# A change to a kernel

A Trainium2 kernel in raw Bass. Each change is traced through the code before it is run; then its result is given, and at the end why.

## The inputs

The reference program's inputs, by name, type and shape:

~~~text
L0_attn_x: float32 [2, 1024, 256]
L0_attn_W_in: float32 [1344, 256]
L0_attn_conv_w: float32 [768, 4]
L0_attn_dt_bias: float32 [64]
L0_attn_A_log: float32 [64]
L0_attn_D: float32 [64]
L0_attn_norm_w: float32 [512]
L0_attn_W_out: float32 [256, 512]
L0_ffn_w_gate: float32 [256, 8]
L0_ffn_w_gate_up: float32 [8, 256, 256]
L0_ffn_w_down: float32 [8, 128, 256]
L0_ffn_w_sh_gate_up: float32 [256, 1024]
L0_ffn_w_sh_down: float32 [512, 256]
L1_attn_w_qkv: float32 [768, 256]
L1_attn_b_qkv: float32 [768]
L1_attn_w_out: float32 [256, 256]
L1_attn_b_out: float32 [256]
L1_ffn_w1: float32 [1024, 256]
L1_ffn_b1: float32 [1024]
L1_ffn_w2: float32 [256, 1024]
L1_ffn_b2: float32 [256]
L2_attn_ln_scale: float32 [256]
L2_attn_ln_bias: float32 [256]
L2_attn_mix_k: float32 [256]
L2_attn_mix_v: float32 [256]
L2_attn_mix_r: float32 [256]
L2_attn_time_first: float32 [256]
L2_attn_time_decay: float32 [256]
L2_attn_Wk: float32 [256, 256]
L2_attn_Wv: float32 [256, 256]
L2_attn_Wr: float32 [256, 256]
L2_attn_Wo: float32 [256, 256]
L2_ffn_wq_gate: int32 [704, 256]
L2_ffn_s_gate: float32 [704]
L2_ffn_wq_up: int32 [704, 256]
L2_ffn_s_up: float32 [704]
L2_ffn_wq_down: int32 [256, 704]
L2_ffn_s_down: float32 [256]
L3_attn_ln1_g: float32 [256]
L3_attn_ln1_b: float32 [256]
L3_attn_ln2_g: float32 [256]
L3_attn_ln2_b: float32 [256]
L3_attn_tm_g: float32 [256]
L3_attn_tm_b: float32 [256]
L3_attn_time_decay: float32 [256]
L3_attn_time_first: float32 [256]
L3_attn_Wk: float32 [256, 256]
L3_attn_Wv: float32 [256, 256]
L3_attn_Wr: float32 [256, 256]
L3_attn_Wo: float32 [256, 256]
L3_attn_bo: float32 [256]
L3_attn_cm_g: float32 [256]
L3_attn_cm_b: float32 [256]
L3_attn_Wck: float32 [256, 1024]
L3_attn_Wcv: float32 [1024, 256]
L3_attn_Wcr: float32 [256, 256]
L3_ffn_router_weight: float32 [8, 256]
L3_ffn_router_bias: float32 [8]
L3_ffn_gate_up_proj: float32 [8, 256, 512]
L3_ffn_gate_up_proj_bias: float32 [8, 512]
L3_ffn_down_proj: float32 [8, 256, 256]
L3_ffn_down_proj_bias: float32 [8, 256]
~~~

## The kernel

This version passes the check below. Parts that the changes do not touch are left out, as marked.

~~~python
from contextlib import ExitStack
import concourse.bass as bass
from concourse import mybir
from concourse.alu_op_type import AluOpType as ALU
F32 = mybir.dt.float32
BF16 = mybir.dt.bfloat16
I32 = mybir.dt.int32
U32 = mybir.dt.uint32
ACT = mybir.ActivationFunctionType
AX = mybir.AxisListType
P = 128
BATCH, SEQ, DIM = 2, 1024, 256
TOKENS = BATCH * SEQ
TILES = TOKENS // P
GROUP = 512
GT = GROUP // P
HALVES = SEQ // GROUP
DK = DIM // P
HID, HEADS, HEAD_P, STATE, CONV_K = 512, 64, 8, 128, 4
# ... lines 20 to 22 left out
N_EXP = 8
SHARED = 4
L0_UNITS = SHARED + N_EXP
COLS = [("conv_w", CONV_BLK * CONV_K), ("D", Z_BLK), ("norm_w", Z_BLK), ("b_qkv", 6), ("b1", 8),
# ... lines 27 to 34 left out
    at, found = 0, {}
# ... lines 36 to 41 left out
L0_ROW_AT, N_L0_ROWS = offsets(L0_ROWS)
# ... lines 43 to 47 left out
class Event:
    def __init__(self, sem, per, credit=0, base=0):
        self.sem, self.per, self.credit, self.base = sem, per, credit, base
    def grant(self, eng):
        eng.sem_inc(self.sem, self.credit)
    def done(self, trip, n=None):
        n = self.per - 1 if n is None else n
        return self.base + self.credit + trip * self.per + n + 1
    def room(self, trip, n=0):
        return self.base + trip * self.per + n + 1
# ... lines 58 to 63 left out
    def wait_filled(self, eng, trip, n):
        eng.wait_ge(self.filled.sem, self.filled.done(trip, n))
# ... lines 66 to 70 left out
def layer0(nc, mem, ctx, io):
    sb, ps, sem = mem.scoped(ctx, "l0")
    BLK = 32
    NB = P // BLK
    PIECES, PH = 4, HEADS // 4
    x, ident, ones = mem.x, mem.ident, mem.ones
    col, row = mem.col, mem.l0_row
    w = mem.l0
    before = sb("before", [P, 1, P])
    after = sb("after", [P, P])
    lower = mem.lower
    exp_a = sb("exp_a", [P, HEADS])
    stats = sb("stats", [P, TILES, 6])
    moments = sb("moments", [P, TILES, 2])
    rstd = sb("rstd", [P, TILES])
    xn = sb("xn", [P, GT, DIM])
    xnT = sb("xnT", [P, DK, GROUP])
# ... lines 88 to 105 left out
    xp = sb("xp", [P, HEADS, 32])
# ... lines 107 to 121 left out
    flat = e[:, :, :, :].rearrange("p a h i -> p (a h i)")
# ... lines 123 to 139 left out
    y_b = Bank(sem, "l0_y_bank", 1 + NCH)
    tok_b = Bank(sem, "l0_tok_bank", 1 + 2 * NCH)
# ... lines 142 to 149 stand in the diff
    pre_ready = Event(sem("l0_pre_ready"), CONV_BLK)
    z_ready = Event(sem("l0_z_ready"), Z_BLK)
# ... lines 152 to 179 left out
    expa_ready = Event(sem("l0_expa_ready"), 1)
# ... lines 181 to 194 left out
    SOFT_AT = 1
    SUMS_AT = 4
# ... lines 197 to 202 stand in the diff
            sp.wait_ge(lc_out, 16 * (g + 1))
            for c in range(NCH):
                n = g * NCH + c
                if n > 0:
                    sp.wait_ge(e_ready.sem, e_ready.done(0, n * PIECES - 1))
                for q in range(NB):
                    rows = lc_d[g, c].rearrange("(q n) -> q n", q=NB)[q:q + 1, :].broadcast_to([BLK, BLK * HEADS])
# ... lines 210 to 216 stand in the diff
        sp.dma_start(l1.w2, io["w2T"].rearrange("(k p) n -> p k n", p=P)).then_inc(l1.sem, 16)
    @block.tensor
    def _(pe):
        def mm(out, lhsT, rhs, start=True, stop=True, **kw):
            return nc.tensor.matmul(out, lhsT, rhs, start=start, stop=stop, **kw)
        def down(g, n):
            u, tiles = down_job(n)
# ... lines 224 to 241 left out
        pe.wait_ge(mem.const_ready, mem.n_const)
        pe.wait_ge(mask_ready.sem, 1)
        with pe.Fori(0, BATCH) as b:
            with pe.Fori(0, HALVES) as half:
                g = b * HALVES + half
                pe.wait_ge(xn_ready.sem, xn_ready.done(g))
                for k, bk in ((0, gate_b), (1, up_b)):
                    bk.wait_room(pe, g, 0)
                    for t in range(GT):
                        last = nc.tensor.transpose(bank[4 + k][:, t * P:(t + 1) * P],
                                                   xn[:, t, k * P:(k + 1) * P], ident[:, :])
# ... lines 253 to 259 stand in the diff
                    for k in range(DK):
                        xt = xnT[:, k, t * P:(t + 1) * P]
                        mm(bank[7][:, 8 * t:8 * t + 8], xt, w.router[:, k, :], k == 0, k == DK - 1)
# ... lines 263 to 275 left out
                pe.wait_ge(w.ffn_sem, 16 * 4)
                for u in range(L0_UNITS):
                    if u >= SHARED:
                        down(g, u - SHARED)
                    if u == SUMS_AT:
# ... lines 281 to 292 left out
                        mm(bank[1][:, 0:256], ones[:, 0:P], a_all).then_inc(off_b.filled.sem, 1)
# ... lines 294 to 306 left out
                def b_and_cb(c):
# ... lines 308 to 311 left out
                    for q in range(NB):
                        part = slice(c * P + q * BLK, c * P + (q + 1) * BLK)
# ... lines 314 to 371 left out
    def _(act):
        act.wait_ge(mem.l0_row_ready, 16)
        nc.scalar.activation(exp_a[:, :], row("A_log"), ACT.Exp).then_inc(expa_ready.sem, 1)
        with act.Fori(0, BATCH) as b:
            with act.Fori(0, HALVES) as half:
# ... lines 377 to 440 left out
                def exps(c, k):
                    n = c * PIECES + k
                    part = bc[:, :, k * PH:(k + 1) * PH]
# ... lines 444 to 455 left out
                for c in range(NCH):
# ... lines 457 to 466 left out
                        place(c + 1)
                        exps(c + 1, PIECES - 1)
# ... lines 469 to 474 stand in the diff
        nc.gpsimd.memset(until[:, :, :], 1.0)
        nc.gpsimd.memset(older[:, :, :], 1.0)
        pool.drain()
        nc.gpsimd.affine_select(out=before[:, 0, :], in_=before[:, 0, :], compare_op=ALU.is_ge, fill=0.0,
                                base=0, pattern=[[1, P]], channel_multiplier=-1)
        nc.gpsimd.affine_select(out=after[:, :], in_=after[:, :], compare_op=ALU.is_gt, fill=0.0,
                                base=0, pattern=[[-1, P]], channel_multiplier=1)
        nc.gpsimd.affine_select(out=within[:, :, :], in_=within[:, :, :], compare_op=ALU.is_ge, fill=0.0,
                                base=0, pattern=[[BLK, NB], [1, BLK]], channel_multiplier=-1)
        nc.gpsimd.affine_select(out=until[:, :, :], in_=until[:, :, :], compare_op=ALU.is_gt, fill=0.0,
                                base=0, pattern=[[0, NB - 1], [-1, P]], channel_multiplier=1)
        nc.gpsimd.affine_select(out=older[:, :, :], in_=older[:, :, :], compare_op=ALU.is_gt, fill=0.0,
                                base=0, pattern=[[BLK, NB], [0, BLK]], channel_multiplier=-1)
        pool.drain()
        nc.gpsimd.affine_select(out=within[:, :, :], in_=within[:, :, :], compare_op=ALU.is_ge, fill=0.0,
                                base=0, pattern=[[-BLK, NB], [0, BLK]], channel_multiplier=1)
# ... lines 491 to 498 stand in the diff
            nc.gpsimd.tensor_scalar(w.out[:, k, :], w.out[:, k, :], col("norm_w", k), None, ALU.mult)
        pool.drain().then_inc(wn_ready.sem, 1)
        with pool.Fori(0, BATCH) as b:
            with pool.Fori(0, HALVES) as half:
                g = b * HALVES + half
                def out_scale(c):
                    pool.wait_ge(ssq_ready.sem, ssq_ready.done(g, c))
                    nc.gpsimd.tensor_tensor(yr[:, 1:2], yr[:, 0:1], mem.neg_half[:, 0:1], ALU.pow).then_inc(
                        yr_ready.sem, 1)
                def differences(c):
                    pool.wait_ge(bc_landed, 16 * NB * (g * NCH + c + 1))
                    for k in range(PIECES):
                        heads = slice(k * PH, (k + 1) * PH)
                        nc.gpsimd.tensor_tensor(bc[:, :, heads], bc[:, :, heads], spread(lc[:, c, heads], 1, BLK),
                                                ALU.subtract).then_inc(dd_ready.sem, 1)
# ... lines 514 to 541 left out
    def _(dve):
        def down_add(g, n):
            u, tiles = down_job(n)
# ... lines 545 to 562 left out
                                           op0=ALU.mult, op1=ALU.add).then_inc(misc_b.freed.sem, 1)
        for bk in (gate_b, up_b, yd_b, off_b, y_b, tok_b, down_b, misc_b):
# ... lines 565 to 597 stand in the diff
                                                   rstd[:, bass.ds(at, 1)], ALU.subtract, ALU.mult)
                last.then_inc(xn_ready.sem, 1)
# ... lines 600 to 765 left out
    def wait_filled(self, eng, trip, job):
        b, n = self.place[job]
        eng.wait_ge(self.filled[b].sem, self.filled[b].done(trip, n))
    def free(self, last, job):
        last.then_inc(self.freed[self.place[job][0]].sem, 1)
HB_TILES = SEQ // P
FFN_BLK = 8
BIT_EPS = 1e-8
def layer1(nc, mem, ctx, io):
    sb, ps, sem = mem.scoped(ctx, "l1")
    x, ident, ones, col, row, w = mem.x, mem.ident, mem.ones, mem.col, mem.row, mem.l1
    stats = sb("stats", [P, TILES, 6])
    moments = sb("moments", [P, TILES, 2])
    rstd = sb("rstd", [P, TILES])
    xn = sb("xn", [P, GT, DIM])
    xnT = sb("xnT", [P, DK, SEQ])
# ... lines 782 to 795 left out
    thr = sb("thr", [P, 2, 2])
    below = pT[:, :, :, :].rearrange("p s a n -> p (s a n)")
    banks = ps("l1_banks", [P, 8, GROUP])
    order = []
    at = 0
    for hf in range(HALVES):
# ... lines 802 to 810 left out
    for qt in range(HB_TILES):
        if qt + 1 < HB_TILES:
            order += score_jobs(qt + 1)
        order += [(("t", qt, i), 4 + i) for i in range(2)]
        if qt > 0:
# ... lines 816 to 823 stand in the diff
    bias_added = Event(sem("l1_bias_added"), HALVES)
    q_ready = Event(sem("l1_q_ready"), DK * HALVES)
    v_ready = Event(sem("l1_v_ready"), 2 * HALVES)
    h_ready = Event(sem("l1_h_ready"), FFN_BLK * HALVES)
    nmax_ready = Event(sem("l1_nmax_ready"), HB_TILES)
    prob_ready = Event(sem("l1_prob_ready"), HB_TILES)
    pT_dve = Event(sem("l1_pT_dve"), HB_TILES)
    pT_act = Event(sem("l1_pT_act"), HB_TILES)
    products = sem("l1_products")
    folded = sem("l1_folded")
    weight_sum = sem("l1_weight_sum")
    weight_mean = sem("l1_weight_mean")
    ternary = sem("l1_ternary")
    block = ctx.enter_context(nc.Block())
    @block.sync
    def _(sp):
        mem.load_l2(sp, io)
    @block.tensor
    def _(pe):
# ... lines 843 to 851 left out
        pe.wait_ge(mem.col_ready, 16)
        for m in range(DK):
            for o in range(DK):
                mm(banks[:, 3, m:m + 1], w.qkv[:, DK + o, m * P:(m + 1) * P], col("b_qkv", o), o == 0, o == DK - 1)
        for o in range(DK):
            last = mm(banks[:, 4, 0:DIM], col("b_qkv", 2 * DK + o).broadcast_to([P, P]), w.out[:, o, :],
                      o == 0, o == DK - 1)
        last.then_inc(products, 1)
# ... lines 860 to 866 stand in the diff
                pe.wait_ge(xn_ready.sem, xn_ready.done(b, hf))
# ... lines 868 to 870 left out
                        last = nc.tensor.transpose(jobs.bank(("xnT", hf, k))[:, t * P:(t + 1) * P],
                                                   xn[:, t, k * P:(k + 1) * P], ident[:, :])
# ... lines 873 to 881 left out
                for t in range(GT // 2):
                    jobs.wait_room(pe, b, ("v", hf, t))
                    for i in range(2):
                        for k in range(DK):
                            at = at0 + (2 * t + i) * P
# ... lines 887 to 892 stand in the diff
                        last = mm(jobs.bank(("f", hf, f)), w.w1[:, k, f * P:(f + 1) * P],
# ... lines 894 to 937 left out
    def _(act):
        act.wait_ge(w.sem, 16 * 4)
        for i, part in enumerate((w.w1, w.w2)):
# ... lines 941 to 944 left out
        with act.Fori(0, BATCH) as b:
# ... lines 946 to 948 left out
                nc.scalar.activation(xnT[:, 1, half], jobs.bank(("xnT", hf, 1)), ACT.Copy).then_inc(xnT_act.sem, 1)
# ... lines 950 to 980 left out
                    turn(qt - 1)
# ... lines 982 to 989 stand in the diff
        pool.wait_ge(folded, 1)
        nc.gpsimd.tensor_tensor(bias_row[:, :], bias_row[:, :], v_bias[:, :], ALU.add)
        pool.drain()
        with pool.Fori(0, BATCH) as b:
            for hf in range(HALVES):
                pool.wait_ge(xn_ready.sem, xn_ready.done(b, hf))
                xg = x[:, bass.ds(b * HB_TILES + hf * GT, GT), :]
                nc.gpsimd.tensor_tensor(xg, xg, spread(bias_row[:, :], 1, GT), ALU.add).then_inc(bias_added.sem, 1)
        w2 = mem.l2
        pool.wait_ge(w2.sem, 16 * 8)
        for part in (w2.gate, w2.up):
            nc.gpsimd.tensor_scalar(part, part.bitcast(I32), ZERO_POINT, None, ALU.subtract)
        downs = [w2.down[0:rows, lo:hi, :] for lo, hi, rows in (
            (0, Q_BLK - 1, P), (Q_BLK - 1, Q_BLK, q_rows(Q_BLK - 1)))]
        for d in downs:
            nc.gpsimd.tensor_scalar(d, d.bitcast(I32), ZERO_POINT, None, ALU.subtract)
        pool.drain()
        for d in downs:
            nc.gpsimd.tensor_tensor(d, d, spread(row("s_down"), 1, d.shape[1])[0:d.shape[0]], ALU.mult)
# ... lines 1009 to 1063 stand in the diff
                    xt = x[:, bass.ds(t0 + 2 * t, 2), :]
                    last = nc.vector.tensor_tensor(xt, xt, jobs.bank(("d", hf, t)).rearrange(
# ... lines 1066 to 1103 left out
def layer2(nc, mem, ctx, io):
    sb, ps, sem = mem.scoped(ctx, "l2")
    x, ident, ones, col, row, w = mem.x, mem.ident, mem.ones, mem.col, mem.row, mem.l2
    stats = sb("stats", [P, TILES, 6])
    moments = sb("moments", [P, TILES, 2])
    rstd = sb("rstd", [P, TILES])
    moments2 = sb("moments2", [P, GT, 2])
    rstd2 = sb("rstd2", [P, GT])
    xn = sb("xn", [P, GT, DIM])
    xnT = sb("xnT", [P, DK, GROUP])
    x2T = sb("x2T", [P, DK, 1 + GROUP])
    keep = sb("keep", [P, 3, DK])
    part = sb("part", [P, DK, GROUP])
# ... lines 1117 to 1134 left out
    ORDER = ["xnT", 0, 1, "x2T", 2, "k", "v", "r", 3, 4, 5, "down", "o"]
    names = []
    for part_ in ORDER:
        if isinstance(part_, int):
            names += [("g", part_), ("u", part_)]
# ... lines 1140 to 1147 stand in the diff
    xT_dve = Event(sem("l2_xT_dve"), 2)
    xT_act = Event(sem("l2_xT_act"), 2)
# ... lines 1150 to 1159 left out
    block = ctx.enter_context(nc.Block())
    @block.sync
    def _(sp):
        mem.load_l3a(sp, io)
        mem.load_l3b(sp, io)
        sp.wait_ge(mem.zeros_ready, 1)
        sp.dma_start(mem.slots_in.rearrange("(n p) d -> p n d", p=P),
                     spread(mem.zeros[:, :], 1, MOE_TILES)).then_inc(mem.cleared, 16)
    @block.tensor
    def _(pe):
# ... lines 1170 to 1179 left out
        with pe.Fori(0, BATCH) as b:
            with pe.Fori(0, HALVES) as half:
# ... lines 1182 to 1198 left out
                pe.wait_ge(xn_ready.sem, xn_ready.done(g, 0))
# ... lines 1200 to 1204 left out
                pe.wait_ge(xn_ready.sem, xn_ready.done(g, 1))
# ... lines 1206 to 1213 left out
                for t in range(GT // 2):
                    jobs.wait_room(pe, g, ("down", t))
# ... lines 1216 to 1232 left out
    def _(act):
        act.wait_ge(mem.col_ready, 16)
        nc.scalar.activation(wdec[:, :], mem.cols[:, COL_AT["time_decay"]:COL_AT["time_decay"] + DK],
                             ACT.Exp).then_inc(decay_exp, 1)
        with act.Fori(0, BATCH) as b:
            with act.Fori(0, HALVES) as half:
                g = b * HALVES + half
                def silu(u):
                    rows = q_rows(u)
                    jobs.wait_filled(act, g, ("g", u))
                    act.wait_ge(h_ready.sem, h_ready.room(g, u))
                    nc.scalar.activation(sg[0:rows, u % 2, :], jobs.bank(("g", u))[0:rows, :], ACT.Silu,
                                         scale=col("s_gate", u)[0:rows, :]).then_inc(silu_ready.sem, 1)
                    jobs.free(act.drain(), ("g", u))
                jobs.wait_filled(act, g, ("xnT", 1))
                nc.scalar.activation(xnT[:, 1, :], jobs.bank(("xnT", 1)), ACT.Copy).then_inc(xT_act.sem, 1)
                jobs.free(act.drain(), ("xnT", 1))
                silu(0)
                silu(1)
                jobs.wait_filled(act, g, ("x2T", 1))
                act.wait_ge(reset_done.sem, reset_done.done(b))
                nc.scalar.activation(x2T[:, 1, 1:], jobs.bank(("x2T", 1)), ACT.Identity, bias=col("ln_bias", 1),
                                     scale=col("ln_scale", 1)).then_inc(xT_act.sem, 1)
                jobs.free(act.drain(), ("x2T", 1))
                silu(2)
                for name, dst in (("k", kk), ("v", vv)):
                    for n in range(DK):
                        jobs.wait_filled(act, g, (name, n))
                        nc.scalar.activation(dst[:, n, :], jobs.bank((name, n)), ACT.Copy).then_inc(kvr_ready.sem, 1)
                        jobs.free(act.drain(), (name, n))
                for n in range(DK):
                    jobs.wait_filled(act, g, ("r", n))
                    nc.scalar.activation(rr[:, n, :], jobs.bank(("r", n)), ACT.Sigmoid).then_inc(kvr_ready.sem, 1)
                    jobs.free(act.drain(), ("r", n))
                for n, buf in enumerate((c1, c2, e2, e1)):
                    act.wait_ge(arg_ready.sem, arg_ready.done(g, n))
                    nc.scalar.activation(buf[:, :, :], buf[:, :, :], ACT.Exp).then_inc(exp_ready.sem, 1)
                for u in range(3, Q_BLK):
                    silu(u)
# ... lines 1272 to 1279 stand in the diff
                pool.wait_ge(moments2_ready.sem, moments2_ready.done(g))
                nc.gpsimd.tensor_tensor(rstd2[:, :], moments2[:, :, 1], mem.neg_half[:, 0:GT], ALU.pow).then_inc(
                    rstd2_ready.sem, 1)
                xg = x[:, bass.ds(g * GT, GT), :]
                nc.gpsimd.tensor_tensor(xg, xg, xn[:, :, :], ALU.add).then_inc(skip_added.sem, 1)
    @block.vector
    def _(dve):
# ... lines 1287 to 1304 stand in the diff
        with dve.Fori(0, BATCH) as b:
            nc.vector.memset(x2T[:, :, 0:1], 0.0)
# ... lines 1307 to 1310 left out
            with dve.Fori(0, HALVES) as half:
# ... lines 1312 to 1320 left out
                def add(name):
                    for t in range(GT // 2):
                        jobs.wait_filled(dve, g, (name, t))
                        xt = x[:, bass.ds(g * GT + 2 * t, 2), :]
                        last = nc.vector.tensor_tensor(xt, xt, jobs.bank((name, t)).rearrange(
# ... lines 1326 to 1331 stand in the diff
                                                   rstd[:, bass.ds(at, 1)], ALU.subtract, ALU.mult)
                last.then_inc(xn_ready.sem, 1)
                dve.drain()
                for t in range(GT):
                    nc.vector.bn_stats(stats[:, t, :], xn[:, t, :])
# ... lines 1337 to 1343 left out
                nc.vector.tensor_copy(xnT[:, 0, :], jobs.bank(("xnT", 0))).then_inc(xT_dve.sem, 1)
# ... lines 1345 to 1349 left out
                last.then_inc(xn_ready.sem, 1)
# ... lines 1351 to 1381 left out
                nc.vector.tensor_tensor(c2[:, :, :], kk[:, :, :], pmax[:, :, 1:], ALU.subtract).then_inc(
# ... lines 1383 to 1391 left out
                nc.vector.tensor_tensor(e1[:, :, :], pmax[:, :, 0:GROUP], q[:, :, :], ALU.subtract).then_inc(
# ... lines 1393 to 1445 left out
def layer3(nc, mem, ctx, io, out):
    sb, ps, sem = mem.scoped(ctx, "l3")
    x, ident, ones, col, row, w = mem.x, mem.ident, mem.ones, mem.col, mem.row, mem.l3
    stats = sb("stats", [P, GT, 6])
    moments = sb("moments", [P, GT, 2])
    rstd = sb("rstd", [P, GT])
    xn = sb("xn", [P, TILES, DIM])
    tmp = sb("tmp", [P, GT, DIM])
    xnT = sb("xnT", [P, DK, GROUP])
# ... lines 1455 to 1500 left out
    flat = xnT[:, :, :].rearrange("p a n -> p (a n)").rearrange("p (a d) -> p a d", d=DIM)
# ... lines 1502 to 1543 left out
        elif step == "vc":
            names += [("vc", n, t) for t in range(GT // 2)]
# ... lines 1546 to 1553 stand in the diff
    turns = [(step, n) for step, n in PLAN if step in ("turn_x", "turn_l", "turn_c")]
    turned_at = {step: i for i, step in enumerate(turns)}
# ... lines 1556 to 1574 left out
    added = Event(sem("l3_added"), TILES)
    out_written = sem("out_written")
    vmix_ready = Event(sem("l3_vmix_ready"), BATCH)
    u_row_ready = Event(sem("l3_u_row_ready"), BATCH)
# ... lines 1579 to 1582 left out
    block = ctx.enter_context(nc.Block())
    @block.sync
    def _(sp):
        sp.dma_start(bias_f[:, :], io["l3_bias"]).then_inc(bias_moved, 16)
        sp.wait_ge(bias_split, 1)
        for i in range(3):
            sp.dma_start(bias_d[i, 0:n_gu].rearrange("(p c) -> p c", p=P), bias_p[:, i, 0:32]).then_inc(bias_moved, 16)
            sp.dma_start(bias_d[i, n_gu:].rearrange("(p c) -> p c", p=P), bias_p[:, i, 32:48]).then_inc(bias_moved, 16)
        sp.wait_ge(bias_moved, 16 * 7)
        sp.dma_start(gu_bias[:, :, :].rearrange("a e n -> a (e n)"), bias_d[:, 0:n_gu]).then_inc(bias_moved, 16)
        sp.dma_start(dn_bias[:, :, :].rearrange("a e n -> a (e n)"), bias_d[:, n_gu:]).then_inc(bias_moved, 16)
        def load(i):
            sp.dma_start(xg[i % 3], mem.slots_in[i * P:(i + 1) * P, :]).then_inc(xg_landed[i % 3], 16)
        sp.wait_ge(scattered, 16 * TOP_K * TILES)
        for i in range(3):
            load(i)
        for i in range(MOE_TILES + 2):
            if i + 3 < MOE_TILES:
                jobs.wait_filled(sp, 0, ("tx", i))
                load(i + 3)
            if i >= 2:
                n = i - 2
                sp.wait_ge(oe_ready.sem, oe_ready.done(0, n))
                sp.dma_start(mem.slots_out[n * P:(n + 1) * P, :], oe[n % 2]).then_inc(oe_out[n % 2], 16)
        out_d = out.rearrange("(g t p) d -> g p t d", p=P, t=GT)
        for g in range(GROUPS):
            sp.wait_ge(added.sem, added.done(0, (g + 1) * GT - 1))
            sp.dma_start(out_d[g], x[:, g * GT:(g + 1) * GT, :]).then_inc(out_written, 16)
        sp.wait_ge(out_written, 16 * GROUPS)
    @block.tensor
    def _(pe):
# ... lines 1614 to 1756 left out
            nc.scalar.activation(xnT[:, 1, :], jobs.bank(("xnT", g, 1)), ACT.Copy).then_inc(turned_act.sem, 1)
# ... lines 1758 to 1918 left out
            nc.vector.tensor_copy(xnT[:, 0, :], jobs.bank(("xnT", g, 0))).then_inc(turned_dve.sem, 1)
# ... lines 1920 to 2141 left out
        self.region, self.at = region, 0
    def __call__(self, blocks, width):
        part = self.region[:, self.at:self.at + blocks * width]
        self.at += blocks * width
        return part.rearrange("p (a b) -> p a b", a=blocks)
class Memory(Named):
    def __init__(self, nc, ctx):
        self.nc, self.ctx = nc, ctx
    def scoped(self, ctx, prefix):
        nc = self.nc
        def sb(name, shape, dt=F32):
            return ctx.enter_context(nc.sbuf_tensor(f"{prefix}_{name}", shape, dt))
        def ps(name, shape, dt=F32):
            return ctx.enter_context(nc.psum_tensor(name, shape, dt))
        def sem(name):
            return self.ctx.enter_context(nc.semaphore(name))
        return sb, ps, sem
    def after_l0(self):
        sb, _, sem = self.scoped(self.ctx, "mid")
# ... lines 2161 to 2170 left out
        w.down = take(Q_BLK, DIM)
        w.sem = sem("w_l2")
# ... lines 2173 to 2176 left out
        w.sem, w.loads = sem("w_l3"), 9
        take = Taker(self.region_a)
        w.gate_up = take(N_EXP * DK, 2 * I_BLK * P)
        w.down = take(N_EXP * I_BLK, DIM)
        w.router = take(DK, N_EXP)
# ... lines 2182 to 2186 left out
    def load_l2(self, sp, io):
        w = self.l2
        sp.dma_start(self.rows[:, :], io["rows"].broadcast_to([P, N_ROWS])).then_inc(self.row_ready, 16)
        for part, name in ((w.gate, "wq_gateT"), (w.up, "wq_upT")):
            sp.dma_start(part.bitcast(I32), io[name].rearrange("(k p) n -> p k n", p=P)).then_inc(w.sem, 16)
        full = (Q_BLK - 1) * P
        down = w.down.bitcast(I32)
        sp.dma_start(down[:, 0:Q_BLK - 1, :], io["wq_downT"][0:full, :].rearrange("(k p) n -> p k n", p=P)).then_inc(
            w.sem, 16)
        sp.dma_start(down[0:QH - full, Q_BLK - 1, :], io["wq_downT"][full:QH, :]).then_inc(w.sem, 16)
        for part, name in ((w.k, "l2_Wk"), (w.v, "l2_Wv"), (w.r, "l2_Wr"), (w.o, "l2_Wo")):
            sp.dma_start(part, io[name].rearrange("(k p) n -> p k n", p=P)).then_inc(w.sem, 16)
    def load_l3a(self, sp, io):
        w = self.l3
        for part, name in ((w.gate_up, "l3_gate_up"), (w.down, "l3_down"), (w.router, "l3_router")):
            sp.dma_start(part, io[name].rearrange("(k p) n -> p k n", p=P)).then_inc(w.sem, 16)
    def load_l3b(self, sp, io):
        w = self.l3
        for part, name in ((w.v, "l3_Wv"), (w.r, "l3_Wr"), (w.o, "l3_Wo"), (w.cr, "l3_Wcr"), (w.ck, "l3_Wck"),
                           (w.cv, "l3_Wcv")):
            sp.dma_start(part, io[name].rearrange("(k p) n -> p k n", p=P)).then_inc(w.sem, 16)
    def col(self, name, n=0):
        at = COL_AT[name] + n
        return self.cols[:, at:at + 1]
    def l0_row(self, name):
        at = L0_ROW_AT[name]
        return self.l0_rows[:, at:at + dict(L0_ROWS)[name]]
# ... lines 2214 to 2220 stand in the diff
    mem.ones = sb("ones", [P, P])
    mem.neg_half = sb("neg_half", [P, TILES])
    mem.lower = sb("lower", [P, N_EXP, N_EXP])
    mem.cols = sb("cols", [P, N_COLS])
    mem.l0_rows = sb("l0_rows", [P, N_L0_ROWS])
    mem.x_ready, mem.col_ready = sem("x_ready"), sem("col_ready")
    mem.l0_row_ready, mem.row_ready = sem("l0_row_ready"), sem("row_ready")
    mem.moments_ready, mem.rstd_ready = sem("moments_ready"), sem("rstd_ready")
    mem.const_ready, mem.n_const = sem("const_ready"), 1
    mem.region_a = sb("region_a", [P, 13088])
    mem.region_b = sb("region_b", [P, 6144])
    w = mem.l0 = Named()
    take = Taker(mem.region_a)
    w.win = take(DK, D_IN)
    w.router = take(DK, N_EXP)
    w.gate_up = take(N_EXP * DK, 256)
    w.sh_gate_up = take(DK, 1024)
    w.down = take(L0_UNITS, DIM)
    w.out = take(Z_BLK, DIM)
    take = Taker(mem.region_b)
    l1 = mem.l1 = Named()
    l1.qkv = take(3 * DK, DIM)
    l1.out = take(DK, DIM)
    mem.l0_e = take(4, 512).rearrange("p a (h i) -> p a h i", h=16)
    mem.l0_bc = take(32, HEADS)
    l1.w1 = mem.region_a[:, 0:DK * FFN_BLK * P].rearrange("p (a b) -> p a b", a=DK)
    at = DK * (D_IN + N_EXP)
    l1.w2 = mem.region_a[:, at:at + FFN_BLK * DIM].rearrange("p (a b) -> p a b", a=FFN_BLK)
    l1.sem = sem("w_l1")
    w.in_sem, w.gate_sem, w.ffn_sem, w.out_sem = sem("w_in"), sem("w_gate"), sem("w_ffn"), sem("w_out")
    def gu(u, k, i):
        if u >= SHARED:
            return w.gate_up[:, (u - SHARED) * DK + k, i * P:(i + 1) * P]
# ... lines 2254 to 2294 stand in the diff
        for layer in (layer1, layer2):
            with ExitStack() as ctx:
                layer(nc, mem, ctx, io)
        with ExitStack() as ctx:
            layer3(nc, mem, ctx, io, out)
def lay_out(v):
# ... lines 2301 to 2323 left out
    cols = np.ascontiguousarray(np.concatenate([parts[n] for n, _ in COLS], axis=1))
# ... lines 2325 to 2328 left out
    gate_up = v["L3_ffn_gate_up_proj"]
# ... lines 2330 to 2348 left out
def kernel(**inputs):
# ... lines 2350 to 2354 left out
    io = {n: nc.dram_tensor(n, a.shape, mybir.dt.from_np(a.dtype), kind="ExternalInput").ap()
# ... lines 2356 to 2360 left out
~~~

## The check

Each version is built for the chip and then run in the instruction-level simulator with its race detector on. The run must end, and the outputs must be finite and agree with the reference within bounds. A version can fail by a data race, a semaphore race, a deadlock, NaN or inf, wrong values, a read of memory that it has not written, or a refusal by the build. The simulator fills memory that was never written with NaN and refuses most reads of bytes that still belong to an earlier tile. The race detector takes semaphore waits and drains, with what follows from them, as order. Queue order serves between TensorE's matmuls and transposes, except in the row-tile case below; on another engine it does not order a compute instruction's write after an earlier compute instruction's read, whatever the distance. It also counts as data races, when nothing orders them, two engines on one PSUM bank and 32-partition quadrant, reads included; two matmuls from different row tiles of one tiling mode into one bank and quadrant; and two Pool instructions in which different Q7 cores both read or both write the same 16 partitions, the cores being counted from each operand's start partition. A wait on an engine's compute instruction covers its earlier compute instructions. Most reads of SBUF or PSUM bytes last written under another tensor's name are refused, padding included.

## Change 1, to the kernel above

~~~diff
--- before.py
+++ after.py
@@ -142,8 +142,8 @@
     EARLY = 2 * SHARED
     down_b = Bank(sem, "l0_down_bank", EARLY + (LATE + 2) // SPREAD)
     misc_b = Bank(sem, "l0_misc_bank", 2 + 2 * NCH)
-    moments_ready = Event(mem.moments_ready, 1, base=0)
-    rstd_ready = Event(mem.rstd_ready, 1, base=0)
+    moments_ready = Event(mem.moments_ready, TILES // GT, base=0 * (TILES // GT))
+    rstd_ready = Event(mem.rstd_ready, TILES // GT, base=0 * (TILES // GT))
     xn_ready = Event(sem("l0_xn_ready"), 1)
     xnT_dve = Event(sem("l0_xnT_dve"), 1)
     xnT_act = Event(sem("l0_xnT_act"), 1)
@@ -197,6 +197,23 @@
     block = ctx.enter_context(nc.Block())
     @block.sync
     def _(sp):
+        x_d = io["x"].rearrange("(g t p) d -> g p t d", p=P, t=GT)
+        sp.dma_start(x[:, 0:GT, :], x_d[0]).then_inc(w.gate_sem, 16)
+        sp.dma_start(w.router, io["w_gate"].rearrange("(k p) n -> p k n", p=P)).then_inc(w.gate_sem, 16)
+        for g in range(1, TILES // GT):
+            sp.dma_start(x[:, g * GT:(g + 1) * GT, :], x_d[g]).then_inc(mem.x_ready, 16)
+        sp.dma_start(w.win, io["W_inT"].rearrange("(k p) n -> p k n", p=P)).then_inc(w.in_sem, 16)
+        sp.dma_start(mem.l0_rows[:, :], io["l0_rows"].broadcast_to([P, N_L0_ROWS])).then_inc(mem.l0_row_ready, 16)
+        sp.dma_start(mem.cols[:, :], io["cols"]).then_inc(mem.col_ready, 16)
+        sp.dma_start(w.sh_gate_up, io["w_sh_gate_up"].rearrange("(k p) n -> p k n", p=P)).then_inc(w.ffn_sem, 16)
+        sp.dma_start(w.gate_up,
+                     io["w_gate_up"].rearrange("(ek p) f -> p ek f", p=P)).then_inc(w.ffn_sem, 16)
+        sp.dma_start(w.down[:, 0:SHARED, :], io["w_sh_down"].rearrange("(e p) n -> p e n", p=P)).then_inc(w.ffn_sem, 16)
+        sp.dma_start(w.down[:, SHARED:, :], io["w_down"].rearrange("(e p) n -> p e n", p=P)).then_inc(w.ffn_sem, 16)
+        sp.dma_start(w.out, io["W_outT"].rearrange("(k p) n -> p k n", p=P)).then_inc(w.out_sem, 16)
+        l1 = mem.l1
+        sp.dma_start(l1.qkv, io["w_qkv"].rearrange("(k p) n -> p k n", p=P)).then_inc(l1.sem, 16)
+        sp.dma_start(l1.out, io["w_attn_outT"].rearrange("(k p) n -> p k n", p=P)).then_inc(l1.sem, 16)
         for g in range(TOKENS // GROUP):
             sp.wait_ge(lc_ready.sem, lc_ready.done(g))
             sp.dma_start(lc_d[g].rearrange("c (p h) -> p c h", p=P), lc[:, :, :]).then_inc(lc_out, 16)
@@ -210,7 +227,6 @@
                     sp.dma_start(bc[q * BLK:(q + 1) * BLK, :, :].rearrange("p i h -> p (i h)"), rows).then_inc(
                         bc_landed, 16)
         last = TOKENS // GROUP - 1
-        l1 = mem.l1
         sp.wait_ge(up_b.filled.sem, up_b.filled.done(last, 5))
         sp.dma_start(l1.w1, io["w1T"].rearrange("(k p) n -> p k n", p=P)).then_inc(l1.sem, 16)
         sp.wait_ge(up_b.filled.sem, up_b.filled.done(last, WIDE - 1))
@@ -253,7 +269,7 @@
                     last.then_inc(bk.filled.sem, 1)
                 pe.wait_ge(xnT_dve.sem, xnT_dve.done(g))
                 pe.wait_ge(xnT_act.sem, xnT_act.done(g))
-                pe.wait_ge(w.gate_sem, 16)
+                pe.wait_ge(w.gate_sem, 32)
                 pe.wait_ge(w.in_sem, 16)
                 misc_b.wait_room(pe, g, 0)
                 for t in range(GT):
@@ -469,6 +485,16 @@
                     square(c)
     @block.gpsimd
     def _(pool):
+        nc.gpsimd.memset(mem.neg_half[:, :], -0.5)
+        nc.gpsimd.memset(mem.lower[:, :, :], 1.0)
+        nc.gpsimd.memset(mem.ones[:, :], 1.0)
+        nc.gpsimd.memset(mem.ident[:, :], 0.0)
+        pool.drain()
+        nc.gpsimd.affine_select(out=mem.ident[:, :], in_=mem.ident[:, :], compare_op=ALU.not_equal, fill=1.0,
+                                base=0, pattern=[[-1, P]], channel_multiplier=1)
+        nc.gpsimd.affine_select(out=mem.lower[:, :, :], in_=mem.lower[:, :, :], compare_op=ALU.is_gt, fill=0.0,
+                                base=0, pattern=[[1, N_EXP], [-1, N_EXP]], channel_multiplier=0)
+        pool.drain().then_inc(mem.const_ready, 1)
         nc.gpsimd.memset(before[:, :, :], 1.0)
         nc.gpsimd.memset(after[:, :], 1.0)
         nc.gpsimd.memset(within[:, :, :], 1.0)
@@ -491,8 +517,11 @@
         nc.gpsimd.affine_select(out=until[:, :, :], in_=until[:, :, :], compare_op=ALU.is_gt, fill=0.0,
                                 base=BLK, pattern=[[BLK, NB - 1], [0, P]], channel_multiplier=-1)
         pool.drain().then_inc(mask_ready.sem, 1)
-        pool.wait_ge(moments_ready.sem, moments_ready.done(0))
-        nc.gpsimd.tensor_tensor(rstd[:, :], moments[:, :, 1], mem.neg_half[:, :], ALU.pow).then_inc(rstd_ready.sem, 1)
+        for n in range(TILES // GT):
+            pool.wait_ge(moments_ready.sem, moments_ready.done(0, n))
+            tiles = slice(n * GT, (n + 1) * GT)
+            nc.gpsimd.tensor_tensor(rstd[:, tiles], moments[:, tiles, 1], mem.neg_half[:, tiles], ALU.pow).then_inc(
+                rstd_ready.sem, 1)
         pool.wait_ge(mem.col_ready, 16)
         pool.wait_ge(w.out_sem, 16)
         for k in range(Z_BLK):
@@ -565,33 +594,37 @@
             bk.freed.grant(dve)
         for ev in (conv_ready, hid_ready, group_done, state_ready, strip_done):
             ev.grant(dve)
-        dve.wait_ge(mem.col_ready, 16)
+        nc.vector.memset(xp[:, :, :], 0.0)
+        dve.wait_ge(w.gate_sem, 32)
+        for n in range(TILES // GT):
+            if n == 1:
+                dve.wait_ge(mem.x_ready, 16 * (TILES // GT - 1))
+            for t in range(n * GT, (n + 1) * GT):
+                nc.vector.bn_stats(stats[:, t, :], x[:, t, :])
+            dve.drain()
+            for t in range(n * GT, (n + 1) * GT):
+                nc.vector.bn_aggr(moments[:, t, :], stats[:, t, :])
+            dve.drain()
+            tiles = slice(n * GT, (n + 1) * GT)
+            nc.vector.tensor_scalar(moments[:, tiles, 1], moments[:, tiles, 1], 1e-5, None, ALU.add).then_inc(
+                moments_ready.sem, 1)
         dve.wait_ge(mem.const_ready, mem.n_const)
         dve.wait_ge(mask_ready.sem, 1)
-        dve.wait_ge(expa_ready.sem, 1)
-        dve.wait_ge(mem.l0_row_ready, 16)
         for q in range(NB):
             rows = slice(q * BLK, (q + 1) * BLK)
             nc.vector.tensor_copy(diag[rows, :], before[rows, 0, rows])
             nc.vector.tensor_copy(turn[:, q, :].rearrange("p (s e) -> p s e", s=4),
                                   ident[:, :].rearrange("p (s r e) -> p s r e", s=4, r=NB)[:, :, q, :])
-        dve.wait_ge(mem.x_ready, 16 * (TILES // GT))
-        for t in range(TILES):
-            nc.vector.bn_stats(stats[:, t, :], x[:, t, :])
-        dve.drain()
-        for t in range(TILES):
-            nc.vector.bn_aggr(moments[:, t, :], stats[:, t, :])
-        dve.drain()
-        nc.vector.tensor_scalar(moments[:, :, 1], moments[:, :, 1], 1e-5, None, ALU.add).then_inc(
-            moments_ready.sem, 1)
-        nc.vector.memset(xp[:, :, :], 0.0)
-        dve.wait_ge(rstd_ready.sem, rstd_ready.done(0))
+        dve.wait_ge(mem.col_ready, 16)
+        dve.wait_ge(expa_ready.sem, 1)
+        dve.wait_ge(mem.l0_row_ready, 16)
         with dve.Fori(0, BATCH) as b:
             nc.vector.memset(pre[:, :, 0:CONV_K - 1], 0.0)
             nc.vector.memset(st[:, :], 0.0)
             dve.drain().then_inc(reset_done.sem, 1)
             with dve.Fori(0, HALVES) as half:
                 g = b * HALVES + half
+                dve.wait_ge(rstd_ready.sem, rstd_ready.done(0, g))
                 for t in range(GT):
                     at = g * GT + t
                     last = nc.vector.tensor_scalar(xn[:, t, :], x[:, at, :], moments[:, at, 0:1],
@@ -816,8 +849,8 @@
             order.append((("o", qt - 1), 6 + (qt - 1) % 2))
     order.append((("o", HB_TILES - 1), 6 + (HB_TILES - 1) % 2))
     jobs = Jobs(mem, banks, BATCH, order)
-    moments_ready = Event(mem.moments_ready, 1, base=1)
-    rstd_ready = Event(mem.rstd_ready, 1, base=1)
+    moments_ready = Event(mem.moments_ready, TILES // GT, base=1 * (TILES // GT))
+    rstd_ready = Event(mem.rstd_ready, TILES // GT, base=1 * (TILES // GT))
     xn_ready = Event(sem("l1_xn_ready"), HALVES)
     xnT_dve = Event(sem("l1_xnT_dve"), HALVES)
     xnT_act = Event(sem("l1_xnT_act"), HALVES)
@@ -860,7 +893,6 @@
         pe.wait_ge(weight_sum, 1)
         mm(banks[:, 0, 0:2], ones[:, :], wabs[:, :]).then_inc(weight_mean, 1)
         pe.wait_ge(folded, 1)
-        pe.wait_ge(ternary, 1)
         with pe.Fori(0, BATCH) as b:
             for hf in range(HALVES):
                 at0 = hf * GROUP
@@ -887,6 +919,7 @@
                             last = mm(jobs.bank(("v", hf, t))[:, i * DIM:(i + 1) * DIM], xnT[:, k, at:at + P],
                                       w_vo[:, k, :], k == 0, k == DK - 1)
                     jobs.fill(last, ("v", hf, t))
+                pe.wait_ge(ternary, 1)
                 for f in range(FFN_BLK):
                     jobs.wait_room(pe, b, ("f", hf, f))
                     for k in range(DK):
@@ -982,8 +1015,11 @@
             turn(HB_TILES - 1)
     @block.gpsimd
     def _(pool):
-        pool.wait_ge(moments_ready.sem, moments_ready.done(0))
-        nc.gpsimd.tensor_tensor(rstd[:, :], moments[:, :, 1], mem.neg_half[:, :], ALU.pow).then_inc(rstd_ready.sem, 1)
+        for n in range(TILES // GT):
+            pool.wait_ge(moments_ready.sem, moments_ready.done(0, n))
+            tiles = slice(n * GT, (n + 1) * GT)
+            nc.gpsimd.tensor_tensor(rstd[:, tiles], moments[:, tiles, 1], mem.neg_half[:, tiles], ALU.pow).then_inc(
+                rstd_ready.sem, 1)
         pool.wait_ge(mem.row_ready, 16)
         nc.gpsimd.tensor_tensor(bias_row[:, :], row("b_out"), row("b2"), ALU.add)
         pool.drain()
@@ -1009,55 +1045,69 @@
     @block.vector
     def _(dve):
         jobs.grant(dve)
-        for t in range(TILES):
-            nc.vector.bn_stats(stats[:, t, :], x[:, t, :])
-        dve.drain()
-        for t in range(TILES):
-            nc.vector.bn_aggr(moments[:, t, :], stats[:, t, :])
-        dve.drain()
-        nc.vector.tensor_scalar(moments[:, :, 1], moments[:, :, 1], 1e-5, None, ALU.add).then_inc(
-            moments_ready.sem, 1)
+        def statistics(n):
+            for t in range(n * GT, (n + 1) * GT):
+                nc.vector.bn_stats(stats[:, t, :], x[:, t, :])
+            dve.drain()
+            for t in range(n * GT, (n + 1) * GT):
+                nc.vector.bn_aggr(moments[:, t, :], stats[:, t, :])
+            dve.drain()
+            tiles = slice(n * GT, (n + 1) * GT)
+            nc.vector.tensor_scalar(moments[:, tiles, 1], moments[:, tiles, 1], 1e-5, None, ALU.add).then_inc(
+                moments_ready.sem, 1)
+        def norm(b, hf):
+            t0 = b * HB_TILES + hf * GT
+            dve.wait_ge(rstd_ready.sem, rstd_ready.done(0, b * HALVES + hf))
+            for t in range(GT):
+                at = t0 + t
+                last = nc.vector.tensor_scalar(xn[:, t, :], x[:, at, :], moments[:, at, 0:1],
+                                               rstd[:, at:at + 1], ALU.subtract, ALU.mult)
+            last.then_inc(xn_ready.sem, 1)
+        statistics(0)
+        statistics(1)
+        norm(0, 0)
         dve.wait_ge(products, 1)
         nc.vector.tensor_copy(w_qk[:, :, :].rearrange("p k n -> p (k n)"), banks[:, 1, :])
         nc.vector.tensor_copy(w_vo[:, :, :].rearrange("p k n -> p (k n)"), banks[:, 2, :])
         nc.vector.tensor_copy(q_bias[:, :], banks[:, 3, 0:DK])
         nc.vector.tensor_copy(v_bias[:, :], banks[:, 4, 0:DIM])
-        dve.drain().then_inc(folded, 1)
         dve.wait_ge(weight_mean, 1)
         n_w = DIM * FFN_BLK * P
         nc.vector.tensor_scalar(thr[:, 0, :], banks[:, 0, 0:2], 1.0 / n_w, BIT_EPS, ALU.mult, ALU.max)
-        dve.drain()
-        nc.vector.tensor_scalar(thr[:, 1, :], thr[:, 0, :], -0.5, None, ALU.mult)
-        dve.drain()
-        nc.vector.tensor_scalar(thr[:, 0, :], thr[:, 0, :], 0.5, None, ALU.mult)
-        dve.drain()
-        for i, part in enumerate((w.w1, w.w2)):
-            flat = part.rearrange("p a n -> p (a n)")
-            nc.vector.tensor_scalar(below[:, :], flat, thr[:, 1, i:i + 1], None, ALU.is_lt)
-            dve.drain()
-            nc.vector.scalar_tensor_tensor(out=flat, in0=flat, scalar=thr[:, 0, i:i + 1], in1=below[:, :],
-                                           op0=ALU.is_gt, op1=ALU.subtract)
-            dve.drain()
-        dve.drain().then_inc(ternary, 1)
-        dve.wait_ge(mem.row_ready, 16)
-        dve.wait_ge(rstd_ready.sem, rstd_ready.done(0))
-        with dve.Fori(0, BATCH) as b:
+        dve.drain().then_inc(folded, 1)
+        def quantise():
+            nc.vector.tensor_scalar(thr[:, 1, :], thr[:, 0, :], -0.5, None, ALU.mult)
+            dve.drain()
+            nc.vector.tensor_scalar(thr[:, 0, :], thr[:, 0, :], 0.5, None, ALU.mult)
+            dve.drain()
+            for i, part in enumerate((w.w1, w.w2)):
+                flat = part.rearrange("p a n -> p (a n)")
+                nc.vector.tensor_scalar(below[:, :], flat, thr[:, 1, i:i + 1], None, ALU.is_lt)
+                dve.drain()
+                nc.vector.scalar_tensor_tensor(out=flat, in0=flat, scalar=thr[:, 0, i:i + 1], in1=below[:, :],
+                                               op0=ALU.is_gt, op1=ALU.subtract)
+                dve.drain()
+            dve.drain().then_inc(ternary, 1)
+        for b in range(BATCH):
             for hf in range(HALVES):
                 t0 = b * HB_TILES + hf * GT
-                for t in range(GT):
-                    at = t0 + t
-                    last = nc.vector.tensor_scalar(xn[:, t, :], x[:, at, :], moments[:, at, 0:1],
-                                                   rstd[:, bass.ds(at, 1)], ALU.subtract, ALU.mult)
-                last.then_inc(xn_ready.sem, 1)
                 jobs.wait_filled(dve, b, ("xnT", hf, 0))
                 nc.vector.tensor_copy(xnT[:, 0, hf * GROUP:(hf + 1) * GROUP], jobs.bank(("xnT", hf, 0))).then_inc(xnT_dve.sem, 1)
                 jobs.free(dve.drain(), ("xnT", hf, 0))
+                if b == 0 and hf == 0:
+                    quantise()
                 for t in range(GT // 2):
                     jobs.wait_filled(dve, b, ("v", hf, t))
                     at = hf * GT + 2 * t
                     nc.vector.tensor_copy(v[:, at:at + 2, :], jobs.bank(("v", hf, t)).rearrange(
                         "p (t d) -> p t d", t=2)).then_inc(v_ready.sem, 1)
                     jobs.free(dve.drain(), ("v", hf, t))
+                if b * HALVES + hf + 1 < BATCH * HALVES:
+                    if b == 0 and hf == 0:
+                        statistics(2)
+                        statistics(3)
+                    jobs.wait_filled(dve, b, ("xnT", hf, 1))
+                    norm((b * HALVES + hf + 1) // HALVES, (hf + 1) % HALVES)
                 dve.wait_ge(bias_added.sem, bias_added.done(b, hf))
                 for t in range(GT // 2):
                     jobs.wait_filled(dve, b, ("d", hf, t))
@@ -1140,8 +1190,8 @@
         else:
             names += [(part_, k) for k in range(2)]
     jobs = Jobs(mem, banks, BATCH * HALVES, [(n, i % 8) for i, n in enumerate(names)])
-    moments_ready = Event(mem.moments_ready, 1, base=2)
-    rstd_ready = Event(mem.rstd_ready, 1, base=2)
+    moments_ready = Event(mem.moments_ready, TILES // GT, base=2 * (TILES // GT))
+    rstd_ready = Event(mem.rstd_ready, TILES // GT, base=2 * (TILES // GT))
     moments2_ready = Event(sem("l2_moments2_ready"), 1)
     rstd2_ready = Event(sem("l2_rstd2_ready"), 1)
     xn_ready = Event(sem("l2_xn_ready"), 2)
@@ -1272,8 +1322,11 @@
     @block.gpsimd
     def _(pool):
         nc.gpsimd.memset(mem.zeros[:, :], 0.0).then_inc(mem.zeros_ready, 1)
-        pool.wait_ge(moments_ready.sem, moments_ready.done(0))
-        nc.gpsimd.tensor_tensor(rstd[:, :], moments[:, :, 1], mem.neg_half[:, :], ALU.pow).then_inc(rstd_ready.sem, 1)
+        for n in range(TILES // GT):
+            pool.wait_ge(moments_ready.sem, moments_ready.done(0, n))
+            tiles = slice(n * GT, (n + 1) * GT)
+            nc.gpsimd.tensor_tensor(rstd[:, tiles], moments[:, tiles, 1], mem.neg_half[:, tiles], ALU.pow).then_inc(
+                rstd_ready.sem, 1)
         with pool.Fori(0, BATCH) as b:
             with pool.Fori(0, HALVES) as half:
                 g = b * HALVES + half
@@ -1287,18 +1340,21 @@
         jobs.grant(dve)
         dve.wait_ge(mem.col_ready, 16)
         h_ready.grant(dve)
-        for t in range(TILES):
-            nc.vector.bn_stats(stats[:, t, :], x[:, t, :])
-        dve.drain()
-        for t in range(TILES):
-            nc.vector.bn_aggr(moments[:, t, :], stats[:, t, :])
-        dve.drain()
-        nc.vector.tensor_scalar(moments[:, :, 1], moments[:, :, 1], 1e-5, None, ALU.add).then_inc(
-            moments_ready.sem, 1)
+        def statistics(n):
+            for t in range(n * GT, (n + 1) * GT):
+                nc.vector.bn_stats(stats[:, t, :], x[:, t, :])
+            dve.drain()
+            for t in range(n * GT, (n + 1) * GT):
+                nc.vector.bn_aggr(moments[:, t, :], stats[:, t, :])
+            dve.drain()
+            tiles = slice(n * GT, (n + 1) * GT)
+            nc.vector.tensor_scalar(moments[:, tiles, 1], moments[:, tiles, 1], 1e-5, None, ALU.add).then_inc(
+                moments_ready.sem, 1)
+        for n in range(TILES // GT):
+            statistics(n)
         mix0 = COL_AT["mix_k"]
         nc.vector.tensor_scalar(keep[:, :, :].rearrange("p a b -> p (a b)"), mem.cols[:, mix0:mix0 + 3 * DK],
                                 -1.0, 1.0, ALU.mult, ALU.add)
-        dve.wait_ge(rstd_ready.sem, rstd_ready.done(0))
         dve.wait_ge(decay_exp, 1)
         nc.vector.tensor_scalar(wdec[:, :], wdec[:, :], -1.0, None, ALU.mult)
         dve.drain()
@@ -1326,6 +1382,7 @@
                             "p (t d) -> p t d", t=2), ALU.add)
                         jobs.free(last, (name, t))
                     dve.drain()
+                dve.wait_ge(rstd_ready.sem, rstd_ready.done(0, g))
                 for t in range(GT):
                     at = g * GT + t
                     last = nc.vector.tensor_scalar(xn[:, t, :], x[:, at, :], moments[:, at, 0:1],
@@ -1546,8 +1603,8 @@
     jobs = Jobs(mem, banks, 1, [(n, i % 8) for i, n in enumerate(names)])
     norm_steps = [(step, n) for step, n in PLAN if step in ("nx", "nl", "nm", "turn", "nc")]
     norm_at = {step: i for i, step in enumerate(norm_steps)}
-    moments_ready = Event(mem.moments_ready, len(norm_steps), base=3)
-    rstd_ready = Event(mem.rstd_ready, len(norm_steps), base=3)
+    moments_ready = Event(mem.moments_ready, len(norm_steps), base=3 * (TILES // GT))
+    rstd_ready = Event(mem.rstd_ready, len(norm_steps), base=3 * (TILES // GT))
     normed = [(step, n) for step, n in PLAN if step in ("nx", "nm", "nc")]
     normed_at = {step: i for i, step in enumerate(normed)}
     normed_ready = Event(sem("l3_normed_ready"), len(normed))
@@ -2214,7 +2271,7 @@
     def row(self, name):
         at = ROW_AT[name]
         return self.rows[:, at:at + dict(ROWS)[name]]
-def start_up(nc, mem, ctx, io):
+def start_up(mem):
     sb, _, sem = mem.scoped(mem.ctx, "all")
     mem.x = sb("x", [P, TILES, DIM])
     mem.ident = sb("ident", [P, P])
@@ -2254,41 +2311,10 @@
         at = i * 512 + u * P
         return w.sh_gate_up[:, k, at:at + P]
     w.gu = gu
-    x_d = io["x"].rearrange("(g t p) d -> g p t d", p=P, t=GT)
-    block = ctx.enter_context(nc.Block())
-    @block.sync
-    def _(sp):
-        for g in range(TILES // GT):
-            sp.dma_start(mem.x[:, g * GT:(g + 1) * GT, :], x_d[g]).then_inc(mem.x_ready, 16)
-        sp.dma_start(mem.l0_rows[:, :], io["l0_rows"].broadcast_to([P, N_L0_ROWS])).then_inc(mem.l0_row_ready, 16)
-        sp.dma_start(mem.cols[:, :], io["cols"]).then_inc(mem.col_ready, 16)
-        sp.dma_start(w.router, io["w_gate"].rearrange("(k p) n -> p k n", p=P)).then_inc(w.gate_sem, 16)
-        sp.dma_start(w.win, io["W_inT"].rearrange("(k p) n -> p k n", p=P)).then_inc(w.in_sem, 16)
-        sp.dma_start(w.out, io["W_outT"].rearrange("(k p) n -> p k n", p=P)).then_inc(w.out_sem, 16)
-        sp.dma_start(w.gate_up,
-                     io["w_gate_up"].rearrange("(ek p) f -> p ek f", p=P)).then_inc(w.ffn_sem, 16)
-        sp.dma_start(w.sh_gate_up, io["w_sh_gate_up"].rearrange("(k p) n -> p k n", p=P)).then_inc(w.ffn_sem, 16)
-        sp.dma_start(w.down[:, SHARED:, :], io["w_down"].rearrange("(e p) n -> p e n", p=P)).then_inc(w.ffn_sem, 16)
-        sp.dma_start(w.down[:, 0:SHARED, :], io["w_sh_down"].rearrange("(e p) n -> p e n", p=P)).then_inc(w.ffn_sem, 16)
-        sp.dma_start(l1.qkv, io["w_qkv"].rearrange("(k p) n -> p k n", p=P)).then_inc(l1.sem, 16)
-        sp.dma_start(l1.out, io["w_attn_outT"].rearrange("(k p) n -> p k n", p=P)).then_inc(l1.sem, 16)
-    @block.gpsimd
-    def _(pool):
-        nc.gpsimd.memset(mem.lower[:, :, :], 1.0)
-        nc.gpsimd.memset(mem.ones[:, :], 1.0)
-        nc.gpsimd.memset(mem.ident[:, :], 0.0)
-        nc.gpsimd.memset(mem.neg_half[:, :], -0.5)
-        pool.drain()
-        nc.gpsimd.affine_select(out=mem.ident[:, :], in_=mem.ident[:, :], compare_op=ALU.not_equal, fill=1.0,
-                                base=0, pattern=[[-1, P]], channel_multiplier=1)
-        nc.gpsimd.affine_select(out=mem.lower[:, :, :], in_=mem.lower[:, :, :], compare_op=ALU.is_gt, fill=0.0,
-                                base=0, pattern=[[1, N_EXP], [-1, N_EXP]], channel_multiplier=0)
-        pool.drain().then_inc(mem.const_ready, 1)
 def build(nc, io, out):
     with ExitStack() as whole:
         mem = Memory(nc, whole)
-        with ExitStack() as ctx:
-            start_up(nc, mem, ctx, io)
+        start_up(mem)
         with ExitStack() as ctx:
             layer0(nc, mem, ctx, io)
         mem.after_l0()
~~~

### Trace

1. Hunks in diff order.
 - L0 `moments_ready`/`rstd_ready`: per 1 becomes 4 (`TILES // GT`), base 0.
 - L0 SP: start-up loads move in; x group 0 and router use `w.gate_sem`, x groups 1 to 3 use `x_ready`.
 - `l1 = mem.l1` moves up; the PE wait on `gate_sem` becomes 32.
 - L0 Pool: constants move in; `rstd` in four parts.
 - L0 DVE: `xp` memset first, statistics in four parts, waits reordered, rstd wait inside the loop.
 - L1 events: per 4, base 4. L1 PE: `ternary` wait moves before the f jobs. L1 Pool: four parts.
 - L1 DVE: `statistics`, `norm`, later `folded`, `quantise` inside the loop, Python loop over b, norm one group ahead, `row_ready` wait gone.
 - L2 events: base 8; four parts; rstd wait inside the loop. L3: base 12.
 - `start_up(mem)` loses its block.

2. Semaphore totals. `moments_ready`: L0 makes four increments, 0 to 4. L1 waits `done(0, n)` = 4 + n + 1 = 5..8. L2 waits 9..12, and L3 starts at 12 + 1 = 13. Each of L0 to L2 increments four times on DVE, and Pool matches on `rstd_ready`. In L0 `done(0, g)` is g + 1, so 1 at the first trip, 3 in the middle, 4 last. The bases agree.

3. Load semaphores. `gate_sem` receives two DMAs, 32 in all. The Trainium skill, on DMA, warns that two DMAs in flight on one semaphore make intermediate values meaningless. Both printed waits, PE and DVE, ask for the full 32. `x_ready` receives three DMAs, 48, and DVE waits `16 * (TILES // GT - 1)` = 48. `ffn_sem` has four loads against 64; `in_sem` and `out_sem` one each against 16. `l1.sem` has qkv, out, w1, w2, and ACT waits 64. No partial count is used.

4. Removed start-up block: which constant is read without its barrier? PE waits `const_ready` and `mask_ready` before the transposes with `ident`. DVE waits both before copying `before` and `ident` into `diag` and `turn`. Pool writes `neg_half`, drains, and reads it later itself. SP reads no constant. ACT begins with `l0_row_ready`, and its bank work depends on PE output, which follows `const_ready`. `cols`: DVE waits `col_ready` before its Fori, Pool before `col("norm_w", k)`. ACT's own lines in the loop are left out. The old block put no wait on the cols DMA either.

5. L0 DVE. n = 0 reads x tiles 0..3 after 32; n = 1 waits for the rest; n = 3 reads 12..15. `bn_stats`, drain, `bn_aggr`, drain, then the in-place add: the RAW pairs are drained. At g = 0 the norm reads `moments` 0..3 and `rstd` 0..3 after `rstd_ready` 1, which Pool raises after its own wait on `moments_ready` 1. `diag` and `turn` are followed by `dve.drain()` before `reset_done`, and PE sees `turn` through `xn_ready`. Pool's four waits need only DVE, whose statistics loop waits only for DMAs. No cycle forms, since DVE asks for `mask_ready` after that loop and Pool raises it before its own.

6. L1 `folded` now follows `dve.wait_ge(weight_mean, 1)`. Can PE be stuck? PE issues the bank 0 matmul with `weight_mean` and only then waits `folded`. `ternary` formerly kept PE off bank 0 until DVE had read it into `thr`. Now `thr[:, 0, :]` is computed and `dve.drain().then_inc(folded, 1)` follows, so PE's first new use of bank 0 is still after the read. Banks 1 to 4 are covered by the same drain.

7. L1 Pool waits for all four moments before its other work, yet DVE issues `statistics(2)` only inside trip (0,0). DVE's path there: statistics 0 and 1; `norm(0, 0)` waits rstd 5, which Pool gives after n = 0; then `products`, `weight_mean`, xnT (0,0), `quantise`, and v of hf 0. PE reaches v before `pe.wait_ge(ternary, 1)`, and no printed line on that path asks for `bias_added`. Pool is blocked at 7 meanwhile but owes nothing there. DVE then raises 7 and 8, Pool finishes, takes `folded`, adds `bias_row`, and sees `xn_ready` 1, so DVE's `bias_added` wait is met. PE's d jobs are freed after that. The suspected cycle is open.

8. `quantise` uses `below`, which is pT, 2 × 8 × 128 = 2048 floats, and rewrites w1 and w2. Could anyone use them at the same time? ACT's pass over w1 and w2 comes before `weight_sum`, then PE, `weight_mean`, DVE. PE reads w1 only after `ternary`; w2 and the attention jobs that lead to pT come later in PE order. After its pass over w1 and w2, ACT writes pT only from such jobs. Inside `quantise`, `thr[:, 1]` is drained before `thr[:, 0]` is overwritten, and each write of `below` is drained before its read and before its next write.

9. `norm` ahead of time: is `xn` overwritten while PE reads it? Trip (0,0) waits the filled signals of ("xnT",0,0) and ("xnT",0,1), so both sets of transposes have ended before `norm(0, 1)`. Trip (0,1): index 2 gives `norm(1, 0)`; (1,0): index 3 gives `norm(1, 1)`; (1,1) is skipped. The four norms raise `xn_ready` to 1..4, as PE's `done(b, hf)` wants. The left-out lines 782 to 795 could alias `xn`; nothing printed does.

10. x in L1. Pool adds the bias to group (b, hf) only after that group's `xn_ready`. `statistics(2)` and `(3)` read tiles 8..15 before `norm(1, 0)` is issued, so Pool's write of 8..11 follows. `norm(0, 1)` reads tiles 4..7 while Pool writes 0..3. An early `bias_added` of 3 does not hurt a DVE wait for 2. DVE's adds for b = 0 touch only tiles 0..7, so the early statistics of 8..15 are final. `norm(0, 0)` reads moments written in `statistics(0)`, ordered through Pool.

11. The removed `row_ready` wait on DVE: the first `bias_added` that DVE waits for comes from Pool after Pool's `row_ready` wait, so later DVE row reads inherit it. Earlier printed DVE lines read no row.

12. L1 Python loop: `rstd[:, at:at + 1]` has integer bounds, at = 0, 7, 15 within 16. `bass.ds(t0 + 2 * t, 2)` now takes integers, which denotes the same slice. The jobs take b = 0, 1 with the same arithmetic as in Fori. Credits are still granted once, outside.

13. L2: all four statistics precede the loop, and Pool serves them before its per-trip work. DVE waits 8 + g + 1 before each norm: 9, 10, 11, 12. The `add` on x lies in the group already normalised, after its statistics. `keep` and `wdec` read nothing from `rstd`.

14. `start_up(mem)`: its printed lines need only `mem`; the DMA and Pool code that used `nc` and `io` is gone. The new operands, [P, 4] slices in SBUF, suit Pool and DVE; SBUF use does not grow.

15. Weighing: no fault has been found. The riskiest new access is `norm` writing `xn` ahead of time in L1, closed by `jobs.wait_filled(dve, b, ("xnT", hf, 1))`; next is Pool's early wait for moments 2 and 3, open because DVE reaches `statistics(3)` needing nothing from Pool after n = 0. The forecast is a pass, with the left-out lines as the remaining doubt.

Verdict before the run: it passes the check (chance of passing: 85 in 100).

### Result

The version passed the check. It also gave the right result on a Trainium2 chip.

## Why change 1 passed

A near version deadlocked:

~~~text
DeadlockException: Deadlock detected!
simulate(): machine quiescent with 8 timeline(s) still parked — deadlock:
  Core 0: PL waits for DVE, DVE waits for PL.
  The program has branches, so an instruction said to be still to come may never run.
  Core 0: PL is stuck at I-3209 (TensorTensor, kernel.py:1021): moments_ready (Sem104) is 7 and must be >= 8. DVE I-3365 (TensorScalarPtr, kernel.py:1056) would add 1, but comes 19 instructions after I-3342, where DVE is stuck; 24 more instructions would add to it.
[cut]
~~~

From that version to this one:

~~~diff
--- before.py
+++ after.py
@@ -1104,6 +1104,7 @@
                     jobs.free(dve.drain(), ("v", hf, t))
                 if b * HALVES + hf + 1 < BATCH * HALVES:
-                    if b * HALVES + hf + 2 < BATCH * HALVES:
-                        statistics(b * HALVES + hf + 2)
+                    if b == 0 and hf == 0:
+                        statistics(2)
+                        statistics(3)
                     jobs.wait_filled(dve, b, ("xnT", hf, 1))
                     norm((b * HALVES + hf + 1) // HALVES, (hf + 1) % HALVES)
~~~

The riskiest place is the first trip of layer1's DVE loop. Pool runs `for n in range(TILES // GT)` over all four `moments_ready` values before it touches `bias_row` or adds the bias. In that trip DVE must pass `dve.wait_ge(bias_added.sem, bias_added.done(b, hf))`, value 1. Layer1's `moments_ready` starts at 4, so Pool needs 5, 6, 7 and 8 first.

Here `statistics(0)` and `statistics(1)` give 5 and 6, and `if b == 0 and hf == 0:` issues `statistics(2)` and `statistics(3)` before the bias wait, giving 7 and 8. Pool needs nothing else from DVE except `folded` and `xn_ready`, both raised earlier.

The near version issued `statistics(b * HALVES + hf + 2)`: only `statistics(2)` in trip (0,0), with `statistics(3)` left for trip (0,1). The message agrees: Pool is at `moments_ready` 7 and needs 8, and the DVE increment is 19 instructions beyond where DVE is stuck. The message does not say what I-3342 is; it is likely the `bias_added` wait.

The rule comes from the code, with the message confirming it: each engine's instructions are issued in its own order, so an increment behind a wait cannot satisfy that wait's own precondition.

The passing version ran correctly in the simulator and on the chip. The near version on a chip: not run.

The trace in hindsight. Step 7 decided it. It followed DVE and Pool through trip (0,0), found Pool blocked at 7 owing nothing to DVE on that path, and placed both `statistics(2)` and `statistics(3)` before the `bias_added` wait. That is the spot where the near version hung.

Step 8 took the shape of pT and its ACT writers from left-out lines; the printed w1 view does give 2 × 8 × 128 = 2048 elements per partition. Step 9 left open an alias of `xn`, and step 4 left open ACT's own lines in layer 0. The pass reports no fault from any of these in the simulator, and the chip run gave the right result.

To carry over. When a reduction is split into parts spread over a loop, and another engine waits for all parts before its loop work, check that every part is issued before the producer's first wait on that other engine's loop work.
